# A change to a kernel

A Trainium2 kernel in raw Bass. Each change is traced through the code before it is run; then its result is given, and at the end why.

## The inputs

The reference program's inputs, by name, type and shape:

~~~text
x: float32 [8, 256, 512]
cond_2048: float32 [8, 512]
L0_cond_Wq: float32 [256, 256]
L0_cond_Wk: float32 [256, 256]
L0_cond_Wv: float32 [256, 256]
L0_cond_b: float32 [1]
L0_ffn_gate_W_packed: int32 [4096, 256]
L0_ffn_gate_scales: float32 [4096, 16]
L0_ffn_up_W_packed: int32 [4096, 256]
L0_ffn_up_scales: float32 [4096, 16]
L0_ffn_down_W_packed: int32 [512, 2048]
L0_ffn_down_scales: float32 [512, 128]
~~~

## The kernel

This version passes the check below. Parts that the changes do not touch are left out, as marked.

~~~python
from contextlib import ExitStack
import concourse.bass as bass
import numpy as np
from concourse import mybir
P = 128
B, C, T = 8, 256, 512
F = 4096
NHEAD, DH = 16, 16
CK = C // P
TT = T // P
BLOCK = 32
QUADS = NHEAD // 4
UNIT_HEADS = P // DH
SEED_ROW = 64
MAX_ROW = 96
STACK_ROWS = 98
SEED_Q = 1024.0
MASK_K = 32768.0
MAX_K = 16.0
SCORE_SCALE = DH ** -0.5
Y_SCALE = 64.0
W_SCALE = 64.0
I_SCALE = 64.0
CODE_SCALE = 2.0 ** 14
GROUPS = 4
UNITS = F // P // GROUPS
CHUNKS = B * C // 512
WORDS = 2 * P + 2 * P + 256
DQ_STEPS = 4
STACK_DMAS = 5
def build(nc, x, mask, bias, wq, wk, wv, packed, scales, out):
    f32, f16, u32 = mybir.dt.float32, mybir.dt.float16, mybir.dt.uint32
    ALU, ACT, AX = mybir.AluOpType, mybir.ActivationFunctionType, mybir.AxisListType
    ctx = ExitStack()
    with ctx:
        def sb(name, shape, dt):
            return ctx.enter_context(nc.sbuf_tensor(name, shape, dt))
        def ps(name, shape, dt):
            return ctx.enter_context(nc.psum_tensor(name, shape, dt))
        def sem(name):
            return ctx.enter_context(nc.semaphore(name))
        y_hi = sb("y_hi", [P, TT, B * C], f16)
        y_lo = sb("y_lo", [P, TT, B * C], f16)
# ... lines 44 to 48 left out
        dq_mag = sb("dq_mag", [P, WORDS], u32)
        dq_w = sb("dq_w", [P, 2, WORDS], f32)
        big = sb("big", [P, 8192], f32)
        p_exp = big[:, :].rearrange("p (a h k q) -> p a h k q", a=2, h=4, k=2)
        acc = big[:, :].rearrange("p (r h) -> p r h", h=T)
        wide = sb("wide", [P, 2 * UNITS * 2 * WORDS], f16)
        half = UNITS * 2 * WORDS
        w_odd = [wide[:, i * half:(i + 1) * half].rearrange("p (u e w) -> p u e w", u=UNITS, e=2) for i in range(2)]
        stack = NHEAD * T
        q_stack = wide[:, 0:stack].rearrange("p (h q) -> p h q", q=T)
        k_stack = wide[:, stack:2 * stack].rearrange("p (h q) -> p h q", q=T)
        v_words = TT * NHEAD * 32
        v_rows = wide[:, 2 * stack:2 * stack + 2 * v_words].bitcast(f32).rearrange(
            "p (k h d) -> p k h d", k=TT, h=NHEAD)
# ... lines 63 to 72 left out
        y_f = sb("y_f", [P, TT, 64], f32)
        y_rec = sb("y_rec", [P, TT, 4], f32)
        maxima = sb("maxima", [P, 2, 16], f32)
        max_rows = [sb("max_hi", [16, P], f16), sb("max_lo", [16, P], f16)]
# ... lines 77 to 92 left out
        seed_dram = nc.dram_tensor("seed_rows", [B, 3, T], f16, kind="Internal").ap()
        qk_dram = nc.dram_tensor("qk_parts", [2, 4, DH, UNIT_HEADS, T], f16, kind="Internal").ap()
        psum = ps("psum", [P, 8, 512], f32)
        p_score, p_max, p_av, p_misc = psum[:, 0:4, :], psum[:, 4:6, :], psum[:, 6, :], psum[:, 7, :]
# ... lines 97 to 103 left out
        setup = sem("setup")
        fixed = sem("fixed")
# ... lines 106 to 115 left out
        qk_lo = sem("qk_lo")
# ... lines 117 to 119 left out
        stack_in = [sem("stack_in0"), sem("stack_in1")]
        max_mm = sem("max_mm")
# ... lines 122 to 125 left out
        max_in = sem("max_in")
        score_mm = sem("score_mm")
        exp_done = sem("exp_done")
        av_done = sem("av_done")
# ... lines 130 to 133 left out
        y_hi_s = sem("y_hi_s")
        y_lo_s = sem("y_lo_s")
# ... lines 136 to 154 left out
        block = ctx.enter_context(nc.Block())
        AHEAD = 10
        PLAN = (
            "A2 m A3 m AO m F1 S0a S1a V1a X d0 m m S2a V1b V1h m S3a m Y S0b MT MH XH YN m m ML S1b A0 m "
            "m A1 m S2b m S3b m Q0a m Q0b m Q0h Q0l",
            "A2 m S0a m d1 K0a K0b m ws K0h S1a m S2a m A3 K0l AO m m S3a Y m MT MH ML S0b m S1b m Q1a YN "
            "m Q1b Q1h m S2b Q1l A0 m m A1 m S3b m",
            "S0a d2 K1a m S1a m K1b K1h m S2a m F0 K1l S3a m A2 m d3 A3 MT AO m MH m S0b ML Y m S1b m V0a "
            "YN m S2b m S3b A0 m m A1 m m",
            "S0a m S1a m A2 m m V0b S2a V0h m m A3 m AO S3a m MT m S0b m Y YN MH m ML S1b m S2b A0 m S3b "
            "U m A1 m m wh",
        )
        WORK = ("Q0", "K0", "Q1", "K1", "V0", "V1")
        def plan(g, first, last):
            tile = AHEAD + sum(steps.split().count("m") for steps in PLAN[:g])
            for step in PLAN[g].split():
                if step in ("A2", "A3", "AO", "Y", "YN") and first and g == 0:
                    continue
                if step in ("MT", "MH", "ML") and last and g == QUADS - 1:
                    continue
                if last and (step in ("X", "XH", "F0") or step[0:2] in WORK and step[0:2] != "V1"):
                    continue
                if step == "m":
                    quad, at = 1 + tile // 16, tile % 16
                    tile += 1
                    if not (last and quad >= QUADS):
                        yield step, (quad, at)
                else:
                    yield step, None
        def of_batch(b, g):
            return (b, g) if g < 4 else (b + 1, g - 4)
        def batches(eng, body):
            body(0, True, False)
            with eng.Fori(1, B - 1) as b:
                body(b, False, False)
            body(B - 1, False, True)
        def wait_from(eng, sem, value):
            if not isinstance(value, int) or value > 0:
                eng.wait_ge(sem, value)
        def chunks(eng, body):
            for g in range(GROUPS):
                if g == 0:
                    body(0, 0)
                with eng.Fori(1 if g == 0 else 0, CHUNKS) as t:
                    body(g, t)
        def wait_apart(eng, spare, sem, value):
            eng.wait_ge(sem, value)
            eng.reg_mov(spare, 0)
        def unit_of(w, u):
            return w[:, u] if isinstance(u, int) else w[:, bass.ds(u, 1)].rearrange("p u e w -> p (u e) w")
        def pair(value):
            return float(np.array([value, value], np.float16).view(np.float32)[0])
        def load_x(sp, b):
            sp.dma_start(x_in, x[b].rearrange("(k p) t -> p k t", p=P)).then_inc(x_loaded, 16)
        def load_unit(sp, n, count):
            wait_from(sp, w_f_s, count)
            sp.dma_start(dq_packed[:, :], packed[n]).then_inc(dq_in, 16)
            sp.dma_start(dq_scales[:, :], scales[n].unsqueeze(1).broadcast_to([8, 16, WORDS])).then_inc(dq_in, 16)
        def store_qk(sp, b, u, side):
            sp.wait_ge(qk_lo, 4 * b + 2 * u + side + 1)
            for n in (2 * side, 2 * side + 1):
                sp.dma_start(qk_dram[u, n].rearrange("r h q -> h r q"), parts[:, u, n]).then_inc(qk_out[u], 16)
        def fill_stack(sp, b, u, first):
            sp.wait_ge(qk_out[u], 64 * b + 64)
            if not first:
                sp.wait_ge(score_mm, 32 * (b - 1) + 16 * u + 16)
            heads = slice(u * UNIT_HEADS, (u + 1) * UNIT_HEADS)
            for j in range(2):
                rows = slice(j * 2 * DH, (j + 1) * 2 * DH)
                sp.dma_start(q_stack[rows, heads, :],
                             qk_dram[u, j:j + 1].broadcast_to([2, DH, UNIT_HEADS, T])).then_inc(stack_in[u], 16)
                sp.dma_start(k_stack[rows, heads, :], qk_dram[u, 2:4]).then_inc(stack_in[u], 16)
            sp.dma_start(k_stack[SEED_ROW:SEED_ROW + 3, heads, :],
                         seed_dram[b].unsqueeze(1).broadcast_to([3, UNIT_HEADS, T])).then_inc(stack_in[u], 16)
        def move_max(sp, b, g):
            sp.wait_ge(max_lo_s, 4 * b + g + 1)
            for i in range(2):
                sp.dma_start(q_stack[MAX_ROW + i:MAX_ROW + i + 1, 4 * g:4 * g + 4, :].rearrange(
                    "o h (t q) -> o (h t) q", q=P), max_rows[i][:, :]).then_inc(max_in, 16)
        def weight_f(pool, n):
            pool.wait_ge(dq_step, DQ_STEPS * n + DQ_STEPS)
            pool.wait_ge(scaled, n + 1)
            wait_from(pool, w_lo_s, n)
            nc.gpsimd.tensor_tensor(dq_w[:, :, :], dq_code[:, :].bitcast(f16).rearrange("p (w e) -> p e w", e=2),
                                    dq_scales[:, :].unsqueeze(1).broadcast_to([P, 2, WORDS]),
                                    ALU.mult).then_inc(w_f_s, 1)
        def weight_scale(act, n):
            act.wait_ge(dq_in, 32 * n + 32)
            nc.scalar.activation(dq_scales[:, :], dq_scales[:, :], ACT.Copy,
                                 scale=CODE_SCALE * W_SCALE).then_inc(scaled, 1)
        def weight_lo(pool, n, w, u):
            wait_apart(pool, pool_spare, w_hi_s, n + 1)
            nc.gpsimd.tensor_tensor(unit_of(w[1], u), dq_w[:, :, :], unit_of(w[0], u),
                                    ALU.subtract).then_inc(w_lo_s, 1)
        def weight_hi(act, n, w, u):
            wait_apart(act, act_spare, w_f_s, n + 1)
            nc.scalar.copy(unit_of(w[0], u), dq_w[:, :, :]).then_inc(w_hi_s, 1)
# ... lines 252 to 270 left out
        def _(sp):
            load_x(sp, 0)
            for i, w in enumerate((wq, wk, wv)):
                sp.dma_start(w_proj[i], w.rearrange("(k p) o -> p k o", p=P)).then_inc(proj_in[i], 16)
            load_unit(sp, 0, 0)
            sp.wait_ge(setup, 3)
            sp.wait_ge(fixed, 2)
            sp.dma_start(seed_dram, seed).then_inc(seed_out, 16)
            store_qk(sp, 0, 0, 0)
            store_qk(sp, 0, 0, 1)
            sp.wait_ge(seed_out, 16)
            fill_stack(sp, 0, 0, True)
            move_max(sp, 0, 0)
            def body(b, first, last):
                for g in range(QUADS):
                    for step, _ in plan(g, first, last):
                        if step == "ML":
                            move_max(sp, *of_batch(b, g + 1))
                        elif step == "X":
                            sp.wait_ge(x_lo_s, b + 1)
                            if first:
                                sp.wait_ge(v_proj, 1)
                            load_x(sp, b + 1)
                        elif step[0:2] in WORK and step[0] != "V" and step[2] == "l":
                            store_qk(sp, b + 1, int(step[1]), "QK".index(step[0]))
                        elif step == "F0":
                            fill_stack(sp, b + 1, 0, False)
                        elif step == "F1":
                            fill_stack(sp, b, 1, first)
                        elif step == "U":
                            load_unit(sp, b + 1, b + 1)
            batches(sp, body)
            sp.wait_ge(av_done, 8 * B)
            for r in range(CHUNKS):
                sp.dma_start(acc[:, 4 * r:4 * r + 4, :],
                             x.rearrange("b (k p) t -> p (b k) t", p=P)[:, 4 * r:4 * r + 4, :]).then_inc(acc_in, 16)
            with sp.Fori(UNITS + 1, GROUPS * UNITS) as n:
                load_unit(sp, n, n)
            for r in range(4 * CHUNKS):
                sp.wait_ge(acc_add, 4 * (GROUPS - 1) * CHUNKS + r + 1)
                sp.dma_start(out[r * P:(r + 1) * P, :], acc[:, r, :]).then_inc(stored, 16)
            sp.wait_ge(stored, 16 * 4 * CHUNKS)
        @block.gpsimd
        def _(pool):
            nc.gpsimd.memset(k_stack[SEED_ROW:MAX_ROW, :, :].bitcast(f32), 0.0).then_inc(fixed, 1)
            pool.wait_ge(fixed, 1)
            nc.gpsimd.memset(k_stack[MAX_ROW:STACK_ROWS, :, :].bitcast(f32), pair(MAX_K)).then_inc(fixed, 1)
            pool.wait_ge(fixed, 2)
            nc.gpsimd.memset(v_rows[:, :, :, :], 0.0).then_inc(fixed, 1)
            pool.wait_ge(fixed, 3)
            nc.gpsimd.memset(v_rows[:, :, :, DH:DH + 1], 1.0 / Y_SCALE).then_inc(fixed, 1)
            pool.wait_ge(fixed, 4)
            nc.gpsimd.memset(ident[:, :], 0.0).then_inc(ident_in, 1)
            pool.wait_ge(ident_in, 1)
            nc.gpsimd.affine_select(out=ident[:, :], in_=ident[:, :], compare_op=ALU.not_equal, fill=1.0, base=0,
                                    pattern=[[-1, P]], channel_multiplier=1).then_inc(ident_in, 1)
            def split_y(b, g):
                q = 4 * b + g
                cols = bass.ds(b * C + g * 64, 64)
                wait_apart(pool, pool_spare, y_norm, q + 1)
                nc.gpsimd.tensor_copy(y_hi[:, :, cols], y_f[:, :, :]).then_inc(y_hi_s, 1)
                wait_apart(pool, pool_spare, y_hi_s, q + 1)
                nc.gpsimd.tensor_tensor(y_lo[:, :, cols], y_f[:, :, :], y_hi[:, :, cols],
                                        ALU.subtract).then_inc(y_lo_s, 1)
            def x_low(b):
                pool.wait_ge(x_hi_s, b + 1)
                nc.gpsimd.tensor_tensor(x_parts[1][:, :, :], x_in, x_parts[0][:, :, :],
                                        ALU.subtract).then_inc(x_lo_s, 1)
            x_low(0)
            def body(b, first, last):
                for g in range(QUADS):
                    for step, _ in plan(g, first, last):
                        if step == "YN":
                            split_y(*((b, g - 1) if g else (b - 1, 3)))
                        elif step == "XH":
                            x_low(b + 1)
                        elif step == "d3":
                            weight_f(pool, b)
                        elif step == "wh":
                            weight_lo(pool, b, weights[0], b)
            batches(pool, body)
            split_y(B - 1, 3)
            for g in range(GROUPS - 1):
                with pool.Fori(0, CHUNKS) as t:
                    for i in range(2):
                        weight_f(pool, (g + 1) * UNITS + 2 * t + i)
                        weight_lo(pool, (g + 1) * UNITS + 2 * t + i, weights[(g + 1) % 2], 2 * t + i)
        @block.scalar
        def _(act):
            def qk_part(b, side, u, first, bank):
                n = 4 * b + 2 * u + side
                if not first:
# ... lines 363 to 366 left out
                scale = (1.0 if first else 1.0 / W_SCALE) if side else any_now[:, :]
                nc.scalar.activation(qk[side][u][0], bank, ACT.Copy, scale=scale).then_inc(qk_hi, 1)
            def v_part(b, u, first, scale):
                act.wait_ge(v_proj, 2 * b + u + 1)
                if not first:
                    act.wait_ge(av_done, 8 * (b - 1) + 4 * u + 4)
                nc.scalar.activation(v_rows[:, :, u * UNIT_HEADS:(u + 1) * UNIT_HEADS, 0:DH],
                                     p_misc.rearrange("p (k h d) -> p k h d", k=TT, h=UNIT_HEADS),
                                     ACT.Copy, scale=scale).then_inc(v_ready, 1)
            def x_high(b):
                act.wait_ge(x_loaded, 16 * b + 16)
                wait_from(act, v_proj, 2 * b)
                nc.scalar.copy(x_parts[0][:, :, :], x_in).then_inc(x_hi_s, 1)
            def max_part(b, g, first):
                q = 4 * b + g
                act.wait_ge(max_t, q + 1)
                if not (first and g == 0):
                    act.wait_ge(max_in, 32 * q)
                nc.scalar.activation(max_rows[0][:, :], p_misc[0:16, 0:P], ACT.Copy,
                                     scale=-1.0 / MAX_K).then_inc(max_hi_s, 1)
            act.dma_start(mask_all[:, 0:T], mask[0].partition_broadcast(P)).then_inc(mask_in, 16)
            act.dma_start(mask_b, mask).then_inc(seed_in, 16)
# ... lines 389 to 392 left out
            for u in range(2):
                for side in range(2):
                    qk_part(0, side, u, True, psum[:, 2 * u + side, :])
            act.wait_ge(fixed, 4)
            v_part(0, 0, True, 1.0)
            x_high(0)
# ... lines 399 to 401 left out
            store_qk(act, 0, 1, 0)
            store_qk(act, 0, 1, 1)
            max_part(0, 0, True)
            def body(b, first, last):
                for g in range(QUADS):
                    q = 4 * b + g
                    for step, arg in plan(g, first, last):
                        if step[0] == "S":
                            h, a = int(step[1]), "ab".index(step[2])
                            act.wait_ge(score_mm, 8 * q + 4 * a + h + 1)
                            wait_from(act, av_done, 2 * q - 1 + a)
                            nc.scalar.activation(p_exp[:, a, h], p_score[:, 2 * (h % 2):2 * (h % 2) + 2, :], ACT.Exp,
                                                 scale=SCORE_SCALE).then_inc(exp_done, 1)
                        elif step == "AO":
                            copy_av(q - 1)
                        elif step == "MH":
                            max_part(*of_batch(b, g + 1), False)
                        elif step[0:2] in WORK and step[2] == "h":
                            u = int(step[1])
                            if step[0] == "V":
                                v_part(b + 1 - u, u, first and u == 1, 1.0 / W_SCALE)
                            else:
                                qk_part(b + 1, "QK".index(step[0]), u, False, p_misc)
                        elif step == "XH":
                            x_high(b + 1)
                        elif step == "ws":
                            weight_scale(act, b)
                        elif step == "wh":
                            weight_hi(act, b, weights[0], b)
            def copy_av(q):
                act.wait_ge(av_done, 2 * q + 2)
                wait_from(act, y_t, q)
                nc.scalar.copy(av_sb[:, :], p_av).then_inc(av_out, 1)
            batches(act, body)
            copy_av(4 * B - 1)
# ... lines 437 to 457 left out
            chunks(act, chunk)
        @block.vector
        def _(dve):
            nc.vector.memset(q_stack[SEED_ROW:MAX_ROW, :, :].bitcast(f32), pair(SEED_Q)).then_inc(setup, 1)
            dve.wait_ge(mask_in, 16)
            nc.vector.reduce_max(any_now[:, :], mask_all[:, 0:T], AX.X).then_inc(any_set, 1)
            dve.wait_ge(seed_in, 32)
            nc.vector.reduce_max(any_b, mask_b, AX.X).then_inc(dve_own, 1)
            nc.vector.tensor_scalar(mask_s, mask_b, 1.0, MASK_K, ALU.subtract, ALU.mult).then_inc(dve_own, 1)
            nc.vector.tensor_scalar(bias_s, bias_b, 1.0 / (SCORE_SCALE * SEED_Q), None, ALU.mult).then_inc(dve_own, 1)
            dve.wait_ge(dve_own, 3)
            nc.vector.tensor_scalar(seed[:, 0, :], mask_s, any_b, None, ALU.mult).then_inc(dve_own, 1)
            nc.vector.tensor_scalar(bias_s, bias_s, any_b, None, ALU.mult).then_inc(dve_own, 1)
            dve.wait_ge(dve_own, 5)
            nc.vector.tensor_copy(bias_hi, bias_s).then_inc(dve_own, 1)
            dve.wait_ge(dve_own, 6)
            nc.vector.tensor_tensor(bias_lo, bias_s, bias_hi, ALU.subtract).then_inc(dve_own, 1)
            nc.vector.tensor_scalar(mask_s, mask_b, 0.0, None, ALU.mult).then_inc(dve_own, 1)
            dve.wait_ge(dve_own, 8)
            nc.vector.tensor_scalar(seed[:, 1, :], mask_s, bias_hi, None, ALU.add).then_inc(setup, 1)
            nc.vector.tensor_scalar(seed[:, 2, :], mask_s, bias_lo, None, ALU.add).then_inc(setup, 1)
            def qk_part(b, side, u, bank, first):
                n = 4 * b + 2 * u + side
                dve.wait_ge(qk_hi, n + 1)
                scale = (1.0 if first else 1.0 / W_SCALE) if side else any_now[:, :]
                nc.vector.scalar_tensor_tensor(out=qk[side][u][1], in0=bank, scalar=scale, in1=qk[side][u][0],
                                               op0=ALU.mult, op1=ALU.subtract).then_inc(qk_lo, 1)
            def reduce_maximum(b, g, n):
                q = 4 * b + g
                if n == 0:
                    wait_from(dve, max_t, q - 1)
                dve.wait_ge(max_mm, 16 * q + n + 1)
                nc.vector.reduce_max(maxima[:, g % 2, n:n + 1], p_max[:, n % 2, :], AX.X).then_inc(max_red, 1)
            def max_part(b, g):
                q = 4 * b + g
                dve.wait_ge(max_hi_s, q + 1)
                nc.vector.scalar_tensor_tensor(out=max_rows[1][:, :], in0=p_misc[0:16, 0:P], scalar=-1.0 / MAX_K,
                                               in1=max_rows[0][:, :], op0=ALU.mult,
                                               op1=ALU.subtract).then_inc(max_lo_s, 1)
            def normalise(q):
                dve.wait_ge(y_t, q + 1)
                nc.vector.reciprocal(y_rec[:, :, :], y_rows[:, :, :, DH]).then_inc(y_rec_s, 1)
                dve.wait_ge(y_rec_s, q + 1)
                wait_from(dve, y_lo_s, q)
                nc.vector.tensor_tensor(y_f[:, :, :].rearrange("p k (h d) -> p k h d", h=4), y_rows[:, :, :, 0:DH],
                                        y_rec[:, :, :].unsqueeze(3).broadcast_to([P, TT, 4, DH]),
# ... lines 504 to 510 left out
            for i in range(3):
                dve.wait_ge(wp_hi_s, i + 1)
                nc.vector.scalar_tensor_tensor(out=w_parts[i][1], in0=w_proj[i], scalar=W_SCALE, in1=w_parts[i][0],
                                               op0=ALU.mult, op1=ALU.subtract).then_inc(wp_lo_s, 1)
            dve.wait_ge(dve_own, 9)
            nc.vector.tensor_scalar(any_key[:, :], any_key[:, :], 1.0 / W_SCALE, None, ALU.mult).then_inc(dve_own, 1)
            dve.wait_ge(dve_own, 10)
            for n in range(16):
                reduce_maximum(0, 0, n)
            max_part(0, 0)
            for n in range(AHEAD):
                reduce_maximum(0, 1, n)
            def body(b, first, last):
                if not last:
                    nc.vector.tensor_copy(any_now[:, :], any_key[:, bass.ds(b + 1, 1)]).then_inc(any_set, 1)
                for g in range(QUADS):
                    for step, arg in plan(g, first, last):
                        if step == "m":
                            reduce_maximum(*of_batch(b, arg[0]), arg[1])
                        elif step == "ML":
                            max_part(*of_batch(b, g + 1))
                        elif step == "YN":
                            normalise(4 * b + g - 1)
                        elif step[0:2] in WORK and step[2] == "l":
                            qk_part(b + 1, "QK".index(step[0]), int(step[1]), p_misc, False)
                        elif step[0] == "d":
                            decode(dve, b, int(step[1]))
# ... lines 538 to 566 left out
        def _(pe):
# ... lines 568 to 572 left out
            def first_v():
                for t in range(TT):
                    for k in range(CK):
                        last = nc.tensor.matmul(p_misc[:, t * P:(t + 1) * P], x_in[:, k, t * P:(t + 1) * P],
                                                w_proj[2][:, k, 0:P], start=(k == 0), stop=(k == CK - 1))
                last.then_inc(v_proj, 1)
            def project_qk(side, u, k):
                for n, (i, j) in enumerate(((0, 0), (0, 1), (1, 0))):
                    last = nc.tensor.matmul(p_misc, w_parts[side][i][:, k, u * P:(u + 1) * P], x_parts[j][:, k, :],
                                            start=(k == 0 and n == 0), stop=(k == CK - 1 and n == 2))
                if k == CK - 1:
                    last.then_inc(qk_proj, 1)
            def project_v(u, i):
                for t in (2 * i, 2 * i + 1):
                    for k in range(CK):
                        for n, (a, c) in enumerate(((0, 0), (0, 1), (1, 0))):
                            last = nc.tensor.matmul(p_misc[:, t * P:(t + 1) * P], x_parts[a][:, k, t * P:(t + 1) * P],
                                                    w_parts[2][c][:, k, u * P:(u + 1) * P],
                                                    start=(k == 0 and n == 0), stop=(k == CK - 1 and n == 2))
                if i == 1:
                    last.then_inc(v_proj, 1)
            def max_tile(b, g, n):
                if n == 0:
                    pe.wait_ge(stack_in[g // 2], 16 * STACK_DMAS * b + 16 * STACK_DMAS)
                wait_from(pe, max_red, 16 * (4 * b + g) + n - 1)
                h, t = 4 * g + n // 4, n % 4
                nc.tensor.matmul(p_max[:, n % 2, :], q_stack[0:MAX_ROW, h, t * P:(t + 1) * P],
                                 k_stack[0:MAX_ROW, h, :], start=True, stop=True).then_inc(max_mm, 1)
            def transpose_maxima(b, g):
                pe.wait_ge(max_red, 16 * (4 * b + g) + 16)
                nc.tensor.transpose(p_misc[0:16, 0:P], maxima[:, g % 2, :], ident[:, :]).then_inc(max_t, 1)
            def scores(b, g, h, a):
                n = 8 * (4 * b + g) + 4 * a + h
                if h == 0 and a == 0:
                    pe.wait_ge(max_in, 32 * (4 * b + g) + 32)
                wait_from(pe, exp_done, n - 1)
                for j in range(2):
                    k = 2 * a + j
                    last = nc.tensor.matmul(p_score[:, 2 * (h % 2) + j, :],
                                            k_stack[0:STACK_ROWS, 4 * g + h, k * P:(k + 1) * P],
                                            q_stack[0:STACK_ROWS, 4 * g + h, :], start=True, stop=True)
                last.then_inc(score_mm, 1)
            def product_v(b, g, k):
                q, a, j = 4 * b + g, k // 2, k % 2
                if j == 0:
                    pe.wait_ge(exp_done, 8 * q + 4 * a + 4)
                if k == 0:
                    pe.wait_ge(v_ready, 2 * b + g // 2 + 1)
                    wait_from(pe, y_norm, q)
                for h in range(4):
                    last = nc.tensor.matmul(p_av[32 * h:32 * h + 32, :], v_rows[:, k, 4 * g + h, :],
                                            p_exp[:, a, h, j, :], start=(k == 0), stop=(k == TT - 1))
                if j == 1:
                    last.then_inc(av_done, 1)
            def transpose_y(q):
                pe.wait_ge(av_out, q + 1)
                for t in range(TT):
                    last = nc.tensor.transpose(p_av[:, t * P:(t + 1) * P], av_sb[:, t * P:(t + 1) * P], ident[:, :])
                last.then_inc(y_t, 1)
            pe.wait_ge(x_loaded, 16)
            for u in range(2):
                for side in range(2):
                    pe.wait_ge(proj_in[side], 16)
                    first_qk(side, u, psum[:, 2 * u + side, :])
            pe.wait_ge(proj_in[2], 16)
            first_v()
            for n in range(16):
                max_tile(0, 0, n)
            pe.wait_ge(v_ready, 1)
            pe.wait_ge(ident_in, 2)
            transpose_maxima(0, 0)
            for n in range(AHEAD):
                max_tile(0, 1, n)
            def three_products(dst, w, cols, i, t, tiles=range(TT)):
                rows = bass.ds(t * 512, 512)
                for k in tiles:
                    c = slice(cols + k // 2 * P, cols + k // 2 * P + P)
                    nc.tensor.matmul(dst, w[0][:, i, k % 2, c], y_hi[:, k, rows], start=(k == 0), stop=False)
                    nc.tensor.matmul(dst, w[0][:, i, k % 2, c], y_lo[:, k, rows], start=False, stop=False)
                    last = nc.tensor.matmul(dst, w[1][:, i, k % 2, c], y_hi[:, k, rows], start=False,
                                            stop=(k == TT - 1))
                return last
            def first_gate_up(n):
                if n == 0:
                    pe.wait_ge(max_red, 16 * 4 * B)
                    pe.wait_ge(y_lo_s, 8)
                    pe.wait_ge(w_lo_s, 1)
                dst = (p_gate, p_up)[n // TT][0]
                done = three_products(dst, weights[0], 2 * P * (n // TT), 0, 0, (n % TT,))
                if n % TT == TT - 1:
                    done.then_inc((gate_mm, up_mm)[n // TT], 1)
            def body(b, first, last):
                misc = (max_lo_s, 4 * b + 1)
                for g in range(QUADS):
                    q = 4 * b + g
                    for step, arg in plan(g, first, last):
                        if step[0] == "S":
                            scores(b, g, int(step[1]), "ab".index(step[2]))
                            if last and g == QUADS - 1:
                                first_gate_up(4 * "ab".index(step[2]) + int(step[1]))
                        elif step == "m":
                            max_tile(*of_batch(b, arg[0]), arg[1])
                        elif step in ("A2", "A3"):
                            product_v(*((b, g - 1) if g else (b - 1, 3)), int(step[1]))
                        elif step in ("A0", "A1"):
                            product_v(b, g, int(step[1]))
                        elif step == "Y":
                            transpose_y(q - 1)
                        elif step == "MT":
                            pe.wait_ge(*misc)
                            transpose_maxima(*of_batch(b, g + 1))
                            misc = (max_lo_s, q + 2)
                        elif step[0:2] in WORK and step[2] in "ab":
                            u, piece = int(step[1]), "ab".index(step[2])
                            if piece == 0:
                                pe.wait_ge(*misc)
                            if step == "V1a":
                                pe.wait_ge(wp_lo_s, 3)
                                pe.wait_ge(x_lo_s, b + 1)
                            if step == "Q0a":
                                pe.wait_ge(x_lo_s, b + 2)
                            if step[0] == "V":
                                project_v(u, piece)
                                misc = (v_ready, 2 * (b + 1 - u) + u + 1)
                            else:
                                side = "QK".index(step[0])
                                project_qk(side, u, piece)
                                misc = (qk_lo, 4 * (b + 1) + 2 * u + side + 1)
            batches(pe, body)
            product_v(B - 1, 3, 2)
            product_v(B - 1, 3, 3)
# ... lines 704 to 747 left out
def by_parity(a, axis):
    shape = a.shape
    a = a.reshape(*shape[:axis], shape[axis] // 256, 128, 2, *shape[axis + 1:])
    return a.swapaxes(axis + 1, axis + 2).reshape(shape)
def kernel(**inputs):
# ... lines 753 to 776 left out
    args = {k: nc.dram_tensor(k, v.shape, mybir.dt.from_np(v.dtype), kind="ExternalInput").ap()
            for k, v in arrays.items()}
    out = nc.dram_tensor("out", (B * C, T), mybir.dt.float32, kind="ExternalOutput").ap()
# ... lines 780 to 784 left out
~~~

## The check

Each version is built for the chip and then run in the instruction-level simulator with its race detector on. The run must end, and the outputs must be finite and agree with the reference within bounds. A version can fail by a data race, a semaphore race, a deadlock, NaN or inf, wrong values, a read of memory that it has not written, or a refusal by the build. The simulator fills memory that was never written with NaN and refuses most reads of bytes that still belong to an earlier tile.

## Change 1, to the kernel above

~~~diff
--- before.py
+++ after.py
@@ -11,9 +11,11 @@
 BLOCK = 32
 QUADS = NHEAD // 4
 UNIT_HEADS = P // DH
-SEED_ROW = 64
-MAX_ROW = 96
-STACK_ROWS = 98
+HALF = 64
+SLOTS = NHEAD // 2
+SEED_ROW = 48
+MAX_ROW = 51
+STACK_ROWS = 53
 SEED_Q = 1024.0
 MASK_K = 32768.0
 MAX_K = 16.0
@@ -27,7 +29,8 @@
 CHUNKS = B * C // 512
 WORDS = 2 * P + 2 * P + 256
 DQ_STEPS = 4
-STACK_DMAS = 5
+STACK_DMAS = 10
+MAX_DMAS = 4
 def build(nc, x, mask, bias, wq, wk, wv, packed, scales, out):
     f32, f16, u32 = mybir.dt.float32, mybir.dt.float16, mybir.dt.uint32
     ALU, ACT, AX = mybir.AluOpType, mybir.ActivationFunctionType, mybir.AxisListType
@@ -49,14 +52,14 @@
         dq_mag = sb("dq_mag", [P, WORDS], u32)
         dq_w = sb("dq_w", [P, 2, WORDS], f32)
         big = sb("big", [P, 8192], f32)
-        p_exp = big[:, :].rearrange("p (a h k q) -> p a h k q", a=2, h=4, k=2)
+        p_exp = big[:, :].rearrange("p (k e i q) -> p k e i q", k=TT, e=2, i=2)
         acc = big[:, :].rearrange("p (r h) -> p r h", h=T)
         wide = sb("wide", [P, 2 * UNITS * 2 * WORDS], f16)
         half = UNITS * 2 * WORDS
         w_odd = [wide[:, i * half:(i + 1) * half].rearrange("p (u e w) -> p u e w", u=UNITS, e=2) for i in range(2)]
         stack = NHEAD * T
-        q_stack = wide[:, 0:stack].rearrange("p (h q) -> p h q", q=T)
-        k_stack = wide[:, stack:2 * stack].rearrange("p (h q) -> p h q", q=T)
+        q_stack = wide[:, 0:stack].rearrange("p (b s q) -> p b s q", b=2, q=T)
+        k_stack = wide[:, stack:2 * stack].rearrange("p (b s q) -> p b s q", b=2, q=T)
         v_words = TT * NHEAD * 32
         v_rows = wide[:, 2 * stack:2 * stack + 2 * v_words].bitcast(f32).rearrange(
             "p (k h d) -> p k h d", k=TT, h=NHEAD)
@@ -155,14 +158,14 @@
         block = ctx.enter_context(nc.Block())
         AHEAD = 10
         PLAN = (
-            "A2 m A3 m AO m F1 S0a S1a V1a X d0 m m S2a V1b V1h m S3a m Y S0b MT MH XH YN m m ML S1b A0 m "
-            "m A1 m S2b m S3b m Q0a m Q0b m Q0h Q0l",
-            "A2 m S0a m d1 K0a K0b m ws K0h S1a m S2a m A3 K0l AO m m S3a Y m MT MH ML S0b m S1b m Q1a YN "
-            "m Q1b Q1h m S2b Q1l A0 m m A1 m S3b m",
-            "S0a d2 K1a m S1a m K1b K1h m S2a m F0 K1l S3a m A2 m d3 A3 MT AO m MH m S0b ML Y m S1b m V0a "
-            "YN m S2b m S3b A0 m m A1 m m",
-            "S0a m S1a m A2 m m V0b S2a V0h m m A3 m AO S3a m MT m S0b m Y YN MH m ML S1b m S2b A0 m S3b "
-            "U m A1 m m wh",
+            "X F1 A2 m S00 m A3 m S01 AO m V1a m S10 m V1b V1h S11 m Y d0 m MT S20 m MH YN m ML S21 m XH A0 S30 m "
+            "Q0a Q0b Q0h m S31 m Q0l A1 m",
+            "A2 m S00 m A3 m S01 AO m d1 K0a m S10 m K0b K0h ws S11 m Y m K0l MT S20 m MH YN m ML S21 m Q1a A0 S30 m "
+            "Q1b Q1h m F0 S31 m Q1l A1 m m",
+            "A2 m S00 m A3 m S01 AO m d2 K1a m S10 m K1b K1h S11 m Y m K1l MT S20 m MH YN m ML S21 m d3 A0 S30 m "
+            "V0a m S31 m A1 m m",
+            "A2 m S00 m A3 m S01 AO m V0b V0h m S10 m S11 m Y m MT S20 m MH YN m ML G1 S21 m U A0 S30 m "
+            "m S31 m A1 m wh m",
         )
         WORK = ("Q0", "K0", "Q1", "K1", "V0", "V1")
         def plan(g, first, last):
@@ -172,7 +175,9 @@
                     continue
                 if step in ("MT", "MH", "ML") and last and g == QUADS - 1:
                     continue
-                if last and (step in ("X", "XH", "F0") or step[0:2] in WORK and step[0:2] != "V1"):
+                if step == "F1" and not first:
+                    continue
+                if last and (step in ("X", "XH", "F0", "G1") or step[0:2] in WORK and step[0:2] != "V1"):
                     continue
                 if step == "m":
                     quad, at = 1 + tile // 16, tile % 16
@@ -183,11 +188,13 @@
                     yield step, None
         def of_batch(b, g):
             return (b, g) if g < 4 else (b + 1, g - 4)
+        def of_side(side, g):
+            return side if g < 4 else 1 - side
+        def head_of(g, e, i):
+            return 8 * (g // 2) + 4 * e + 2 * (g % 2) + i
         def batches(eng, body):
-            body(0, True, False)
-            with eng.Fori(1, B - 1) as b:
-                body(b, False, False)
-            body(B - 1, False, True)
+            for b in range(B):
+                body(b, b % 2, b == 0, b == B - 1)
         def wait_from(eng, sem, value):
             if not isinstance(value, int) or value > 0:
                 eng.wait_ge(sem, value)
@@ -214,23 +221,27 @@
             sp.wait_ge(qk_lo, 4 * b + 2 * u + side + 1)
             for n in (2 * side, 2 * side + 1):
                 sp.dma_start(qk_dram[u, n].rearrange("r h q -> h r q"), parts[:, u, n]).then_inc(qk_out[u], 16)
-        def fill_stack(sp, b, u, first):
+        def fill_stack(sp, b, side, u, again):
             sp.wait_ge(qk_out[u], 64 * b + 64)
-            if not first:
-                sp.wait_ge(score_mm, 32 * (b - 1) + 16 * u + 16)
-            heads = slice(u * UNIT_HEADS, (u + 1) * UNIT_HEADS)
-            for j in range(2):
-                rows = slice(j * 2 * DH, (j + 1) * 2 * DH)
-                sp.dma_start(q_stack[rows, heads, :],
-                             qk_dram[u, j:j + 1].broadcast_to([2, DH, UNIT_HEADS, T])).then_inc(stack_in[u], 16)
-                sp.dma_start(k_stack[rows, heads, :], qk_dram[u, 2:4]).then_inc(stack_in[u], 16)
-            sp.dma_start(k_stack[SEED_ROW:SEED_ROW + 3, heads, :],
-                         seed_dram[b].unsqueeze(1).broadcast_to([3, UNIT_HEADS, T])).then_inc(stack_in[u], 16)
-        def move_max(sp, b, g):
+            if again:
+                sp.wait_ge(score_mm, 32 * (b - 2) + 16 * u + 16)
+            slots = slice(4 * u, 4 * u + 4)
+            for e in range(2):
+                r, heads = HALF * e, slice(4 * e, 4 * e + 4)
+                sp.dma_start(q_stack[r:r + 32, side, slots, :],
+                             qk_dram[u, 0:1, :, heads].broadcast_to([2, DH, 4, T])).then_inc(stack_in[u], 16)
+                sp.dma_start(q_stack[r + 32:r + 48, side, slots, :], qk_dram[u, 1, :, heads]).then_inc(stack_in[u], 16)
+                sp.dma_start(k_stack[r:r + 32, side, slots, :], qk_dram[u, 2:4, :, heads]).then_inc(stack_in[u], 16)
+                sp.dma_start(k_stack[r + 32:r + 48, side, slots, :], qk_dram[u, 2, :, heads]).then_inc(stack_in[u], 16)
+                sp.dma_start(k_stack[r + SEED_ROW:r + SEED_ROW + 3, side, slots, :],
+                             seed_dram[b].unsqueeze(1).broadcast_to([3, 4, T])).then_inc(stack_in[u], 16)
+        def move_max(sp, b, side, g):
             sp.wait_ge(max_lo_s, 4 * b + g + 1)
-            for i in range(2):
-                sp.dma_start(q_stack[MAX_ROW + i:MAX_ROW + i + 1, 4 * g:4 * g + 4, :].rearrange(
-                    "o h (t q) -> o (h t) q", q=P), max_rows[i][:, :]).then_inc(max_in, 16)
+            for e in range(2):
+                for i in range(2):
+                    r = HALF * e + MAX_ROW + i
+                    sp.dma_start(q_stack[r:r + 1, side, 2 * g:2 * g + 2, :].rearrange(
+                        "o h (t q) -> o (h t) q", q=P), max_rows[i][8 * e:8 * e + 8, :]).then_inc(max_in, 16)
         def weight_f(pool, n):
             pool.wait_ge(dq_step, DQ_STEPS * n + DQ_STEPS)
             pool.wait_ge(scaled, n + 1)
@@ -273,19 +284,20 @@
             for i, w in enumerate((wq, wk, wv)):
                 sp.dma_start(w_proj[i], w.rearrange("(k p) o -> p k o", p=P)).then_inc(proj_in[i], 16)
             load_unit(sp, 0, 0)
-            sp.wait_ge(setup, 3)
+            sp.wait_ge(setup, 4)
             sp.wait_ge(fixed, 2)
             sp.dma_start(seed_dram, seed).then_inc(seed_out, 16)
             store_qk(sp, 0, 0, 0)
             store_qk(sp, 0, 0, 1)
             sp.wait_ge(seed_out, 16)
-            fill_stack(sp, 0, 0, True)
-            move_max(sp, 0, 0)
-            def body(b, first, last):
+            fill_stack(sp, 0, 0, 0, False)
+            move_max(sp, 0, 0, 0)
+            def body(b, side, first, last):
                 for g in range(QUADS):
                     for step, _ in plan(g, first, last):
                         if step == "ML":
-                            move_max(sp, *of_batch(b, g + 1))
+                            nb, ng = of_batch(b, g + 1)
+                            move_max(sp, nb, of_side(side, g + 1), ng)
                         elif step == "X":
                             sp.wait_ge(x_lo_s, b + 1)
                             if first:
@@ -294,13 +306,15 @@
                         elif step[0:2] in WORK and step[0] != "V" and step[2] == "l":
                             store_qk(sp, b + 1, int(step[1]), "QK".index(step[0]))
                         elif step == "F0":
-                            fill_stack(sp, b + 1, 0, False)
+                            fill_stack(sp, b + 1, 1 - side, 0, not first)
                         elif step == "F1":
-                            fill_stack(sp, b, 1, first)
+                            fill_stack(sp, b, side, 1, False)
+                        elif step == "G1":
+                            fill_stack(sp, b + 1, 1 - side, 1, not first)
                         elif step == "U":
                             load_unit(sp, b + 1, b + 1)
             batches(sp, body)
-            sp.wait_ge(av_done, 8 * B)
+            sp.wait_ge(av_done, 16 * B)
             for r in range(CHUNKS):
                 sp.dma_start(acc[:, 4 * r:4 * r + 4, :],
                              x.rearrange("b (k p) t -> p (b k) t", p=P)[:, 4 * r:4 * r + 4, :]).then_inc(acc_in, 16)
@@ -312,10 +326,9 @@
             sp.wait_ge(stored, 16 * 4 * CHUNKS)
         @block.gpsimd
         def _(pool):
-            nc.gpsimd.memset(k_stack[SEED_ROW:MAX_ROW, :, :].bitcast(f32), 0.0).then_inc(fixed, 1)
-            pool.wait_ge(fixed, 1)
-            nc.gpsimd.memset(k_stack[MAX_ROW:STACK_ROWS, :, :].bitcast(f32), pair(MAX_K)).then_inc(fixed, 1)
-            pool.wait_ge(fixed, 2)
+            for e in range(2):
+                nc.gpsimd.memset(k_stack[HALF * e + 32:HALF * e + 64].bitcast(f32), pair(MAX_K)).then_inc(fixed, 1)
+                pool.wait_ge(fixed, e + 1)
             nc.gpsimd.memset(v_rows[:, :, :, :], 0.0).then_inc(fixed, 1)
             pool.wait_ge(fixed, 3)
             nc.gpsimd.memset(v_rows[:, :, :, DH:DH + 1], 1.0 / Y_SCALE).then_inc(fixed, 1)
@@ -326,18 +339,19 @@
                                     pattern=[[-1, P]], channel_multiplier=1).then_inc(ident_in, 1)
             def split_y(b, g):
                 q = 4 * b + g
-                cols = bass.ds(b * C + g * 64, 64)
+                hi, lo = (y[:, :, bass.ds(b * C + (g // 2) * P, P)].rearrange(
+                    "p t (e l c) -> p t e l c", e=2, l=2)[:, :, :, g % 2, :] for y in (y_hi, y_lo))
+                f = y_f[:, :, :].rearrange("p t (e c) -> p t e c", e=2)
                 wait_apart(pool, pool_spare, y_norm, q + 1)
-                nc.gpsimd.tensor_copy(y_hi[:, :, cols], y_f[:, :, :]).then_inc(y_hi_s, 1)
+                nc.gpsimd.tensor_copy(hi, f).then_inc(y_hi_s, 1)
                 wait_apart(pool, pool_spare, y_hi_s, q + 1)
-                nc.gpsimd.tensor_tensor(y_lo[:, :, cols], y_f[:, :, :], y_hi[:, :, cols],
-                                        ALU.subtract).then_inc(y_lo_s, 1)
+                nc.gpsimd.tensor_tensor(lo, f, hi, ALU.subtract).then_inc(y_lo_s, 1)
             def x_low(b):
                 pool.wait_ge(x_hi_s, b + 1)
                 nc.gpsimd.tensor_tensor(x_parts[1][:, :, :], x_in, x_parts[0][:, :, :],
                                         ALU.subtract).then_inc(x_lo_s, 1)
             x_low(0)
-            def body(b, first, last):
+            def body(b, side, first, last):
                 for g in range(QUADS):
                     for step, _ in plan(g, first, last):
                         if step == "YN":
@@ -369,7 +383,7 @@
             def v_part(b, u, first, scale):
                 act.wait_ge(v_proj, 2 * b + u + 1)
                 if not first:
-                    act.wait_ge(av_done, 8 * (b - 1) + 4 * u + 4)
+                    act.wait_ge(av_done, 16 * (b - 1) + 8 * u + 8)
                 nc.scalar.activation(v_rows[:, :, u * UNIT_HEADS:(u + 1) * UNIT_HEADS, 0:DH],
                                      p_misc.rearrange("p (k h d) -> p k h d", k=TT, h=UNIT_HEADS),
                                      ACT.Copy, scale=scale).then_inc(v_ready, 1)
@@ -381,7 +395,7 @@
                 q = 4 * b + g
                 act.wait_ge(max_t, q + 1)
                 if not (first and g == 0):
-                    act.wait_ge(max_in, 32 * q)
+                    act.wait_ge(max_in, 16 * MAX_DMAS * q)
                 nc.scalar.activation(max_rows[0][:, :], p_misc[0:16, 0:P], ACT.Copy,
                                      scale=-1.0 / MAX_K).then_inc(max_hi_s, 1)
             act.dma_start(mask_all[:, 0:T], mask[0].partition_broadcast(P)).then_inc(mask_in, 16)
@@ -402,15 +416,15 @@
             store_qk(act, 0, 1, 0)
             store_qk(act, 0, 1, 1)
             max_part(0, 0, True)
-            def body(b, first, last):
+            def body(b, side, first, last):
                 for g in range(QUADS):
                     q = 4 * b + g
                     for step, arg in plan(g, first, last):
                         if step[0] == "S":
-                            h, a = int(step[1]), "ab".index(step[2])
-                            act.wait_ge(score_mm, 8 * q + 4 * a + h + 1)
-                            wait_from(act, av_done, 2 * q - 1 + a)
-                            nc.scalar.activation(p_exp[:, a, h], p_score[:, 2 * (h % 2):2 * (h % 2) + 2, :], ACT.Exp,
+                            k, i = int(step[1]), int(step[2])
+                            act.wait_ge(score_mm, 8 * q + 2 * k + i + 1)
+                            wait_from(act, av_done, 4 * q - 3 + k)
+                            nc.scalar.activation(p_exp[:, k, :, i], p_score[:, 2 * i:2 * i + 2, :], ACT.Exp,
                                                  scale=SCORE_SCALE).then_inc(exp_done, 1)
                         elif step == "AO":
                             copy_av(q - 1)
@@ -429,7 +443,7 @@
                         elif step == "wh":
                             weight_hi(act, b, weights[0], b)
             def copy_av(q):
-                act.wait_ge(av_done, 2 * q + 2)
+                act.wait_ge(av_done, 4 * q + 4)
                 wait_from(act, y_t, q)
                 nc.scalar.copy(av_sb[:, :], p_av).then_inc(av_out, 1)
             batches(act, body)
@@ -458,7 +472,8 @@
             chunks(act, chunk)
         @block.vector
         def _(dve):
-            nc.vector.memset(q_stack[SEED_ROW:MAX_ROW, :, :].bitcast(f32), pair(SEED_Q)).then_inc(setup, 1)
+            for e in range(2):
+                nc.vector.memset(q_stack[HALF * e + 32:HALF * e + 64].bitcast(f32), pair(SEED_Q)).then_inc(setup, 1)
             dve.wait_ge(mask_in, 16)
             nc.vector.reduce_max(any_now[:, :], mask_all[:, 0:T], AX.X).then_inc(any_set, 1)
             dve.wait_ge(seed_in, 32)
@@ -520,7 +535,7 @@
             max_part(0, 0)
             for n in range(AHEAD):
                 reduce_maximum(0, 1, n)
-            def body(b, first, last):
+            def body(b, side, first, last):
                 if not last:
                     nc.vector.tensor_copy(any_now[:, :], any_key[:, bass.ds(b + 1, 1)]).then_inc(any_set, 1)
                 for g in range(QUADS):
@@ -591,39 +606,39 @@
                                                     start=(k == 0 and n == 0), stop=(k == CK - 1 and n == 2))
                 if i == 1:
                     last.then_inc(v_proj, 1)
-            def max_tile(b, g, n):
+            def max_tile(b, side, g, n):
                 if n == 0:
                     pe.wait_ge(stack_in[g // 2], 16 * STACK_DMAS * b + 16 * STACK_DMAS)
                 wait_from(pe, max_red, 16 * (4 * b + g) + n - 1)
-                h, t = 4 * g + n // 4, n % 4
-                nc.tensor.matmul(p_max[:, n % 2, :], q_stack[0:MAX_ROW, h, t * P:(t + 1) * P],
-                                 k_stack[0:MAX_ROW, h, :], start=True, stop=True).then_inc(max_mm, 1)
+                e, i, t = n // 8, n // 4 % 2, n % 4
+                rows, s = slice(HALF * e, HALF * e + MAX_ROW), 2 * g + i
+                nc.tensor.matmul(p_max[:, n % 2, :], q_stack[rows, side, s, t * P:(t + 1) * P],
+                                 k_stack[rows, side, s, :], start=True, stop=True).then_inc(max_mm, 1)
             def transpose_maxima(b, g):
                 pe.wait_ge(max_red, 16 * (4 * b + g) + 16)
                 nc.tensor.transpose(p_misc[0:16, 0:P], maxima[:, g % 2, :], ident[:, :]).then_inc(max_t, 1)
-            def scores(b, g, h, a):
-                n = 8 * (4 * b + g) + 4 * a + h
-                if h == 0 and a == 0:
-                    pe.wait_ge(max_in, 32 * (4 * b + g) + 32)
+            def scores(b, side, g, k, i):
+                n = 8 * (4 * b + g) + 2 * k + i
+                if k == 0 and i == 0:
+                    pe.wait_ge(max_in, 16 * MAX_DMAS * (4 * b + g) + 16 * MAX_DMAS)
                 wait_from(pe, exp_done, n - 1)
-                for j in range(2):
-                    k = 2 * a + j
-                    last = nc.tensor.matmul(p_score[:, 2 * (h % 2) + j, :],
-                                            k_stack[0:STACK_ROWS, 4 * g + h, k * P:(k + 1) * P],
-                                            q_stack[0:STACK_ROWS, 4 * g + h, :], start=True, stop=True)
+                for e in range(2):
+                    rows, s = slice(HALF * e, HALF * e + STACK_ROWS), 2 * g + i
+                    last = nc.tensor.matmul(p_score[:, 2 * i + e, :], k_stack[rows, side, s, k * P:(k + 1) * P],
+                                            q_stack[rows, side, s, :], start=True, stop=True)
                 last.then_inc(score_mm, 1)
             def product_v(b, g, k):
-                q, a, j = 4 * b + g, k // 2, k % 2
-                if j == 0:
-                    pe.wait_ge(exp_done, 8 * q + 4 * a + 4)
+                q = 4 * b + g
+                pe.wait_ge(exp_done, 8 * q + 2 * k + 2)
                 if k == 0:
                     pe.wait_ge(v_ready, 2 * b + g // 2 + 1)
                     wait_from(pe, y_norm, q)
-                for h in range(4):
-                    last = nc.tensor.matmul(p_av[32 * h:32 * h + 32, :], v_rows[:, k, 4 * g + h, :],
-                                            p_exp[:, a, h, j, :], start=(k == 0), stop=(k == TT - 1))
-                if j == 1:
-                    last.then_inc(av_done, 1)
+                for e in range(2):
+                    for i in range(2):
+                        r = 64 * e + 32 * i
+                        last = nc.tensor.matmul(p_av[r:r + 32, :], v_rows[:, k, head_of(g, e, i), :],
+                                                p_exp[:, k, e, i, :], start=(k == 0), stop=(k == TT - 1))
+                last.then_inc(av_done, 1)
             def transpose_y(q):
                 pe.wait_ge(av_out, q + 1)
                 for t in range(TT):
@@ -637,12 +652,12 @@
             pe.wait_ge(proj_in[2], 16)
             first_v()
             for n in range(16):
-                max_tile(0, 0, n)
+                max_tile(0, 0, 0, n)
             pe.wait_ge(v_ready, 1)
             pe.wait_ge(ident_in, 2)
             transpose_maxima(0, 0)
             for n in range(AHEAD):
-                max_tile(0, 1, n)
+                max_tile(0, 0, 1, n)
             def three_products(dst, w, cols, i, t, tiles=range(TT)):
                 rows = bass.ds(t * 512, 512)
                 for k in tiles:
@@ -661,17 +676,18 @@
                 done = three_products(dst, weights[0], 2 * P * (n // TT), 0, 0, (n % TT,))
                 if n % TT == TT - 1:
                     done.then_inc((gate_mm, up_mm)[n // TT], 1)
-            def body(b, first, last):
+            def body(b, side, first, last):
                 misc = (max_lo_s, 4 * b + 1)
                 for g in range(QUADS):
                     q = 4 * b + g
                     for step, arg in plan(g, first, last):
                         if step[0] == "S":
-                            scores(b, g, int(step[1]), "ab".index(step[2]))
+                            scores(b, side, g, int(step[1]), int(step[2]))
                             if last and g == QUADS - 1:
-                                first_gate_up(4 * "ab".index(step[2]) + int(step[1]))
+                                first_gate_up(2 * int(step[1]) + int(step[2]))
                         elif step == "m":
-                            max_tile(*of_batch(b, arg[0]), arg[1])
+                            nb, ng = of_batch(b, arg[0])
+                            max_tile(nb, of_side(side, arg[0]), ng, arg[1])
                         elif step in ("A2", "A3"):
                             product_v(*((b, g - 1) if g else (b - 1, 3)), int(step[1]))
                         elif step in ("A0", "A1"):
@@ -695,9 +711,9 @@
                                 project_v(u, piece)
                                 misc = (v_ready, 2 * (b + 1 - u) + u + 1)
                             else:
-                                side = "QK".index(step[0])
-                                project_qk(side, u, piece)
-                                misc = (qk_lo, 4 * (b + 1) + 2 * u + side + 1)
+                                part = "QK".index(step[0])
+                                project_qk(part, u, piece)
+                                misc = (qk_lo, 4 * (b + 1) + 2 * u + part + 1)
             batches(pe, body)
             product_v(B - 1, 3, 2)
             product_v(B - 1, 3, 3)
~~~

### Trace

1. The diff in order.
 - Constants: `SEED_ROW` 48, `MAX_ROW` 51, `STACK_ROWS` 53, `STACK_DMAS` 10, `MAX_DMAS` 4.
 - Views: `p_exp` becomes (k e i q); `q_stack` and `k_stack` become (b s q), with two sides of 8 slots.
 - `PLAN` is rewritten with steps S{k}{i}, `F1` for the first batch only, and a new `G1`.
 - `batches` is unrolled in Python and passes `side`.
 - `fill_stack` and `move_max` issue 10 and 4 DMAs. `setup` goes to 4. The gpsimd and vector memsets cover partitions 32:64 and 96:128.
 - `split_y` writes permuted columns. `av_done` counts 4 per quad.
 - `max_tile` and `scores` take row halves, with e = 0 or 1; `product_v` loops over e and i.

2. Stack contents. Per half, q rows 0-31 hold q_hi twice and rows 32-47 q_lo; k rows hold k_hi, k_lo, k_hi. The products are hi·hi, hi·lo and lo·hi. Rows 48-50 are SEED_Q against the three seed rows; rows 51-52 are the maxima against MAX_K. `max_tile` reads `HALF * e + MAX_ROW`, 51 rows; scores read 53. All those rows are written: the memsets fill 32-63 and 96-127, and the DMAs fill the rest. The DMAs follow `sp.wait_ge(setup, 4)` (two memsets plus `seed[:, 1]` and `seed[:, 2]`) and `sp.wait_ge(fixed, 2)`. Closed.

3. Head order. Slot `2 * g + i` in half e is head 8u + 4e + 2(g%2) + i, because the fill puts heads 4e..4e+3 of unit u in slots 4u..4u+3. `head_of` gives the same number. The maxima columns run e, i, t, and `max_rows[i][8 * e:8 * e + 8]` goes to slots 2g and 2g+1. In `split_y`, channel u·128 + e·64 + (g%2)·32 + c matches the `(e l c)` view. Three free dims per operand, as in `normalise`. Consistent.

4. Could two row tiles meet in one PSUM bank? The PSUM page of the Trainium skill says different row tiles may not write one bank at the same time. Scores go to `p_score[:, 2 * i + e, :]`, so each bank keeps one e. `max_tile` puts both halves in banks n%2, with e changing at n = 8. The wait `16 * (4 * b + g) + n - 1` requires tile n-2, the bank's previous user, to be reduced already. Closed by that wait.

5. Exponents and products. Score n = 8q+2k+i waits for exp_done n-1, which frees its bank pair. Exp S{k}{i} waits for av_done 4q-3+k, which is product k of the previous quad. In each group A2 precedes S20 and A3 precedes S30; A0 and A1 of the previous group precede S00 and S10. `product_v` waits for 8q+2k+2, both exponents of that k. `AO` needs 4q+4 with q-1 substituted, so 4q, met by A3. A0 waits for y_norm q, and YN stands before it. No cycle here.

6. Two sides. `fill_stack` of batch b waits for score_mm 32(b-2)+16u+16, the last score that read this side for unit u. `F0` in group 1 comes before tile 48, the first of batch b+1. `G1` follows `ML` of group 3, which waits on the maxima of (b+1, 0), so PE has passed its stack_in[1] waits for batch b. No ambiguous increment is seen.

7. The max tiles. `plan` starts with `tile = AHEAD + sum(steps.split().count("m") ...)`, so every batch begins at tile 10. Quad is `1 + tile // 16`. Batch b must therefore end at tile 73, which is (b+1, 1, n = 9), for the next to continue with n = 10. That needs 64 `m` in the four strings.

8. Count of new `PLAN[0]`, by the step before each m: A2 1, S00 2, A3 3, AO 4, V1a 5, S10 6, S11 7, d0 8, S20 9, YN 10, S21 11, S30 12, Q0h 13, S31 14, A1 15. Fifteen. Old `PLAN[0]`: A2, A3, AO, two after d0, V1h, S3a, two after YN, A0, one more, A1, S2b, S3b, Q0a, Q0b: sixteen.

9. New `PLAN[1]`: A2, S00, A3, AO, K0a, S10, S11, Y, S20, YN, S21, S30, Q1h, S31, A1 and one more: 16. `PLAN[2]`: A2, S00, A3, AO, K1a, S10, S11, Y, S20, YN, S21, S30, V0a, S31, A1 and one more: 16. `PLAN[3]`: A2, S00, A3, AO, V0h, S10, S11, Y, S20, YN, S21, S30, one more, S31, A1, wh: 16. The sum is 63.

10. Does an MT hang within batch 0? Group starts are 10, 25, 41 and 57. By MT, eight m have run in each: tiles through 17, 32, 48 and 64. The needed ends are 15, 31, 47 and 63. All present, so batch 0 proceeds.

11. Does anything supply the missing tile? Batch 0 ends at tile 10+63-1 = 72, quad 5, n = 8, that is (1, 1, 8). Batch 1 restarts at tile 10, (1, 1, 10). Tile n = 9 is in no list, and the prologue's AHEAD loop issues only for batch 0. PE and DVE read the same `plan`, so both skip it.

12. Numbers at batch 1, q = 5, 16q = 80. After batch 0 both max_mm and max_red can reach 89. For n = 10 PE waits for max_red ≥ 80+10-1 = 89, met, and max_mm becomes 90. DVE's `dve.wait_ge(max_mm, 16 * q + n + 1)` asks for 91 and stops. At its next m, n = 11, PE waits for max_red ≥ 90, but max_red stays at 89, since the only increment is the reduce behind DVE's wait. Between those two m PE has only S00, which `exp_done` and `max_in` serve without DVE passing its wait: the maxima of (1, 0) were moved by ML in group 3 of batch 0. PE waits for DVE and DVE for PE, for ever.

13. Remaining places: the x_in reload is held by x_lo_s and v_proj; the `max_in` count of 64 per quad matches four DMAs. The left-out lines (`decode`, `chunk`, parts of `normalise`) do not issue the numbered tile. Forecast: batch 0 completes its plan, then early in batch 1 PE and DVE stop on max_red 90 and max_mm 91. This holds on every schedule, and no earlier fault was found, so a deadlock is met first.

Verdict before the run: it deadlocks (chance of passing: 3 in 100).

### Result

The version deadlocked.

~~~text
DeadlockException: Deadlock detected!
simulate(): machine quiescent with 44 timeline(s) still parked — deadlock:
  core 0 I-1226: parked on SemWait { wait: SyncWait { sync_type: semaphore, id: 132, ant_name: Some("score_mm"), wait_mode: sem_ge_imm, wait_value: Some(34), wait_reg: None }, receive_overhead_ns: 4 }
  core 0 I-158: parked on SemWait { wait: SyncWait { sync_type: semaphore, id: 130, ant_name: Some("max_lo_s"), wait_mode: sem_ge_imm, wait_value: Some(6), wait_reg: None }, receive_overhead_ns: 0 }
  core 0 I-3040: parked on SemWait { wait: SyncWait { sync_type: semaphore, id: 126, ant_name: Some("max_mm"), wait_mode: sem_ge_imm, wait_value: Some(91), wait_reg: None }, receive_overhead_ns: 7 }
  core 0 I-5450: parked on SemWait { wait: SyncWait { sync_type: semaphore, id: 127, ant_name: Some("max_red"), wait_mode: sem_ge_imm, wait_value: Some(90), wait_reg: None }, receive_overhead_ns: 29 }
[cut]
~~~

## Trying a fix

Steps 7 to 12 found it: max_mm 91 is the vector engine's wait for tile n = 10 of quad 5, max_red 90 is TensorE's for n = 11. `PLAN[0]` has fifteen `m`. A sixteenth there restores the 64 per batch; the message is cut after these waits.

~~~diff
--- before.py
+++ after.py
@@ -160,5 +160,5 @@
         PLAN = (
             "X F1 A2 m S00 m A3 m S01 AO m V1a m S10 m V1b V1h S11 m Y d0 m MT S20 m MH YN m ML S21 m XH A0 S30 m "
-            "Q0a Q0b Q0h m S31 m Q0l A1 m",
+            "Q0a Q0b Q0h m S31 m Q0l A1 m m",
             "A2 m S00 m A3 m S01 AO m d1 K0a m S10 m K0b K0h ws S11 m Y m K0l MT S20 m MH YN m ML S21 m Q1a A0 S30 m "
             "Q1b Q1h m F0 S31 m Q1l A1 m m",
~~~

The counts become 16, 16, 16 and 16, so each batch ends at tile 73 and the next resumes at n = 10. Both engines read the same list, and the new step ends group 0 after `A1`, as in groups 1 and 2. Later group starts move to 26, 42 and 58; the stack fills still precede tiles 48 and 64. The main risk is a race or a stale count in a left-out line that the deadlock hid. Chance of passing: 80 in 100.

The patched version passed the check.

The pass confirms the count of 64 and shows no second fault in the simulator; the patched version was not run on a chip. The patch cures the fault: it restores the missing tile, with no added wait and no part of the change given up. Two forecast phrases are too wide. "each batch ends at tile 73" fails for the last batch, whose `m` steps from tile 48 on are skipped by `if not (last and quad >= QUADS)`. "the stack fills still precede tiles 48 and 64" holds for `F0`, which fills the unit that both tiles read. `G1` stands in the list after tile 67; it fills unit 1, first read by tile 16 of the next batch's count.

## Why change 1 failed

The rule comes from the code: `tile` restarts at `AHEAD` in every batch, so the four `PLAN` strings must together hold 4 × 16 = 64 `m`. With fewer, a numbered tile is left out, and here a semaphore wait asks for a count that only instructions held behind that wait could supply. Before the change the strings kept that total, sixteen of them in `PLAN[0]`. A chip would hang too (not run).

The trace in hindsight. The forecast before the run was right, with the real cause. Steps 7 to 12 decided it and hold: the count of fifteen in step 8, the sum in step 9, and the two waits that step 12 derived, both in the message. The printed `score_mm` wait fits step 12's claim that S00 still runs. The pass of the patched version supports the closings in steps 2 to 6 under the simulator; it settles nothing about the chip for the row tiles of step 4. Step 13 set left-out lines aside, and the finding does not rest on them.

To carry over. When a hand-written step list is rewritten, and a counter derived from it restarts each trip at a fixed offset, count the steps and check that each trip ends where the next begins.
